# A change to a kernel

A Trainium2 kernel in raw Bass. Each change is traced through the code before it is run; then its result is given, and at the end why.

## The inputs

From the reference program:

~~~python
kernel_name = 'mk_flamingo_gated_d1_seqx_r8_a998d9'
~~~

The reference program's inputs, by name, type and shape:

~~~text
x: float32 [4, 256, 256]
ctx_1024: float32 [4, 256, 128]
g_xattn: float32 [1]
g_ffn: float32 [1]
L0_xattn_in_proj_w: float32 [256, 128]
L0_xattn_conv_w: float32 [256, 4]
L0_xattn_conv_b: float32 [256]
L0_xattn_x_proj_w: float32 [40, 256]
L0_xattn_dt_proj_w: float32 [256, 8]
L0_xattn_dt_proj_b: float32 [256]
L0_xattn_A_log: float32 [256, 16]
L0_xattn_D: float32 [256]
L0_ffn_gate_w: float32 [256, 8]
L0_ffn_w0: float32 [8, 256, 512]
L0_ffn_w1: float32 [8, 256, 512]
L0_ffn_wo: float32 [8, 512, 256]
L0_ffn_decoder_segment_ids: int32 [4, 256]
L0_ffn_decoder_positions: int32 [4, 256]
~~~

## The kernel

This version passes the check below. Parts that the changes do not touch are left out, as marked.

~~~python
from contextlib import ExitStack
import numpy as np
import concourse.bass as bass
from concourse import mybir
F32 = mybir.dt.float32
F32R = mybir.dt.float32r
I32 = mybir.dt.int32
U32 = mybir.dt.uint32
ALU = mybir.AluOpType
ACT = mybir.ActivationFunctionType
AX_X = mybir.AxisListType.X
P = 128
B, L, DX = 4, 256, 256
DM, DI, DS, DC, DR = 128, 256, 16, 4, 8
E, MH, TOPK = 8, 512, 2
TOK = B * L
NBLK = TOK // P
NQ = 2
QB = B // NQ
QT = QB * L
QBLK = QT // P
NT = NQ * DS * 2
SLOTS = (TOK * TOPK - E) // P + E
EPS = 1e-5
# ... lines 25 to 40 stand in the diff
C_RING = 4
def build(nc, x, ctx_1024, g_xattn, g_ffn, in_proj_w, conv_w, conv_b, x_proj_w, dt_proj_w, dt_proj_b,
          A_log, D, gate_w, w0, w1, wo, out):
    stack = ExitStack()
    with stack:
        def sb(name, shape, dt=F32):
            return stack.enter_context(nc.sbuf_tensor(name, shape, dt))
        def sem(name):
# ... lines 49 to 59 left out
        ctx_sb = early_part(NBLK * DM).rearrange("p (t d) -> p t d", t=NBLK)
# ... lines 61 to 90 left out
        xs = sb("xs", [P, NBLK, DX])
        ident = sb("ident", [P, P])
        ones = sb("ones", [P, P])
        scaled_id = sb("scaled_id", [P, P])
        before = sb("before", [P, P])
# ... lines 96 to 106 left out
        stats = sb("stats", [P, 2, NBLK, 6])
        mv = sb("mv", [P, 2, NBLK, 2])
        vare = sb("vare", [P, 2, NBLK])
        std = sb("std", [P, 2, NBLK])
        rstd = sb("rstd", [P, 2, NBLK])
        nmr = sb("nmr", [P, NBLK])
# ... lines 113 to 115 left out
        diag_D = lg[:, DX:2 * DX].rearrange("p (h e) -> p h e", h=2)
        ended = lg[:, 0:SLOTS * E].rearrange("p (s e) -> p s e", e=E)
        gc, gc_gz = sb("gc", [P, 2, E]), sb("gc_gz", [P, 2, E])
        base = sb("base", [P, NBLK, E])
# ... lines 120 to 135 stand in the diff
        tiles = sb("tiles", [P, E])
        tile_end = sb("tile_end", [P, E])
        first_slot = sb("first_slot", [P, E])
        iota_s = sb("iota_s", [P, SLOTS, E])
        iota_c = sb("iota_c", [P, 1, COLS])
# ... lines 141 to 147 stand in the diff
        row_f = sb("row_f", [P, NQ, TOPK, QBLK])
        tile_i = sb("tile_i", [P, NQ, TOPK, QBLK], I32)
        slot_of = sb("slot_of", [P, NQ * TOPK * QBLK])
        spare = sb("spare", [P, COLS])
        y_at = sb("y_at", [P, COLS], U32)
        x_at = sb("x_at", [P, COLS], U32)
        gap = sb("gap", [P, NBLK])
        egap = sb("egap", [P, NBLK])
        eden = sb("eden", [P, NBLK])
        wts = sb("wts", [P, NQ, TOPK, QBLK])
        w_at = sb("w_at", [P, COLS])
# ... lines 159 to 164 left out
        row_hot = overlay("row_hot", [P, NQ * TOPK * QBLK, P], at_states)
        slot_w = overlay("slot_w", [P, 2, NQ * TOPK * QBLK, COLS], at_dA)
        w_hi, w_lo = (overlay(name, [P, NQ * TOPK * QBLK], at_dA + (6 + i) * 512) for i, name in enumerate(("w_hi", "w_lo")))
        slot_id = overlay("slot_id", [P, NQ * TOPK * QBLK, COLS], at_hC + 2 * DX * 4)
# ... lines 169 to 193 left out
        LOGITS, RANKS = ((bank[7], bank[7]), (bank[0], bank[1])), bank[2]
# ... lines 195 to 197 left out
        ld = {n: sem("ld_" + n) for n in ("ctx", "inw", "convw", "small", "x", "gates", "w", "wo")}
        consts = sem("consts")
        tapw_ok, ctxT_ps, ctxT_ok, tapT_ps, tapT_ok = map(sem, ("tapw_ok", "ctxT_ps", "ctxT_ok", "tapT_ps", "tapT_ok"))
        smallT_ps, small_ok, Aexp_ok, Aneg_ok, sel_ok = map(sem, ("smallT_ps", "small_ok", "Aexp_ok", "Aneg_ok", "sel_ok"))
        tanh_ok, stats_ok, std_ok, rstd_ok, zs_ok = map(sem, ("tanh_ok", "stats_ok", "std_ok", "rstd_ok", "zs_ok"))
        inwT_ps_ok, inwT_ok, xi_ps = map(sem, ("inwT_ps_ok", "inwT_ok", "xi_ps"))
        taps_ok = [sem("taps_ok0"), sem("taps_ok1")]
        conv_ps, u_ok, xd_ps, dt_ok, bc_hi, bc_lo, draw_ps, abs_ok, relu_ok, sp_exp_ok, sp_ln_ok, one_plus, rest_ok, base_ok = map(
            sem, ("conv_ps", "u_ok", "xd_ps", "dt_ok", "bc_hi", "bc_lo", "draw_ps", "abs_ok", "relu_ok", "sp_exp_ok", "sp_ln_ok",
                  "one_plus", "rest_ok", "base_ok"))
        delta_ok, du_ok = sem("delta_ok"), sem("du_ok")
        delta_ps, delta_copied, du_pool = map(sem, ("delta_ps", "delta_copied", "du_pool"))
        dec_clear, b_ps, c_ps, c_ok = sem("dec_clear"), sem("b_ps"), sem("c_ps"), sem("c_ok")
        diag_ok, gz_ok, x2_ps, logits_ok = sem("diag_ok"), sem("gz_ok"), sem("x2_ps"), sem("logits_ok")
        exp_done, dbu_done, scan_done, hc_done, y_done = map(sem, ("exp_done", "dbu_done", "scan_done", "hc_done", "y_done"))
        row_f_ok = sem("row_f_ok")
        x_stored, row_hot_ok, slot_id_ok, table_ps, y_at_ok, x_at_ok = map(
            sem, ("x_stored", "row_hot_ok", "slot_id_ok", "table_ps", "y_at_ok", "x_at_ok"))
        x2_ok, stats2_ok, std2_ok, rstd2_ok, xn_ok, logit_ps = map(
            sem, ("x2_ok", "stats2_ok", "std2_ok", "rstd2_ok", "xn_ok", "logit_ps"))
        gc_ok, xT_turned, xT_kept, base_ps, base_kept = map(
            sem, ("gc_ok", "xT_turned", "xT_kept", "base_ps", "base_kept"))
# ... lines 220 to 226 stand in the diff
        x_in = [sem("x_in0"), sem("x_in1")]
        xT_ps, xT_ok, g_ps, u_ps, silu_ok, hid_ok, hidT_ps, hidT_ok, hidT_split, WO_ok, WO_split, y_ps, y_sb = map(
            sem, ("xT_ps", "xT_ok", "g_ps", "u_ps", "silu_ok", "hid_ok", "hidT_ps", "hidT_ok", "hidT_split", "WO_ok", "WO_split",
                  "y_ps", "y_sb"))
        y_out = [sem("y_out0"), sem("y_out1")]
        slot_hot_ok, wts_ok, slot_w_ok, w_at_ps, w_at_ok = map(sem, ("slot_hot_ok", "wts_ok", "slot_w_ok", "w_at_ps", "w_at_ok"))
        stored = sem("stored")
        block = stack.enter_context(nc.Block())
        def whole_part(i):
            w, e, k = SPLITS[i]
            return (W0, W1)[w][:, e, k, :]
        def hi_part(i):
            w, e, k = SPLITS[i]
            return (W0_hi, W1_hi)[w][:, e, k, :]
        def lo_part(i):
            w, e, k = SPLITS[i]
            return (W0_lo, W1_lo)[w][:, e, k, :]
        def delta_and_du(eng, c):
            eng.wait_ge(sp_ln_ok, c + 1)
            eng.wait_ge(base_ok, c + 1)
            eng.tensor_tensor(delta[c], sp_ln[c], sp_rest[c], ALU.add).then_inc(delta_ok, 1)
            eng.wait_ge(delta_ok, c + 1)
            eng.tensor_tensor(du[c], delta[c], u[:, c // 2, c % 2, :], ALU.mult).then_inc(du_ok, 1)
        @block.sync
        def _(sp):
# ... lines 252 to 254 left out
            sp.dma_start(xs[:, :, :], x.rearrange("b (r p) d -> p (b r) d", p=P)).then_inc(ld["x"], 16)
# ... lines 256 to 264 left out
            def store_x2(q):
                sp.wait_ge(x2_ok, (q + 1) * QB)
                sp.dma_start(out[q * QT:(q + 1) * QT, :].rearrange("(t p) d -> p t d", p=P),
                             xs[:, q * QBLK:(q + 1) * QBLK, :]).then_inc(stored, 16)
# ... lines 269 to 272 left out
            sp.wait_ge(hc_done, NT - 1)
            sp.wait_ge(exp_done, NT)
            sp.wait_ge(dbu_done, NT)
            load_WO(0)
            load_WO(1)
            sp.wait_ge(last_hc, 1)
            load_WO(3)
            store_rows(0)
            sp.wait_ge(x2_ps, NQ * QB)
# ... lines 282 to 287 left out
        def _(pool):
            pool.memset(ident[:, :], 0.0).then_inc(consts, 1)
            pool.wait_ge(consts, 1)
            pool.affine_select(out=ident[:, :], in_=ident[:, :], compare_op=ALU.not_equal, fill=1.0, base=0,
                               pattern=[[-1, P]], channel_multiplier=1).then_inc(consts, 1)
            pool.memset(BC[:, :, :].bitcast(F32), 0.0).then_inc(consts, 1)
# ... lines 294 to 303 stand in the diff
                                 (iota_s, [[1, SLOTS], [0, E]])):
                pool.iota(tab[:, :, :], pattern=pattern, base=0, channel_multiplier=0,
                          allow_small_or_imprecise_dtypes=True).then_inc(consts, 1)
            pool.iota(iota_row[:, :], pattern=[[1, P]], base=0, channel_multiplier=0,
                      allow_small_or_imprecise_dtypes=True).then_inc(consts, 1)
            pool.iota(result_id[:, :, :, :], pattern=[[QT, NQ], [0, TOPK], [P, QBLK]], base=1, channel_multiplier=1,
                      allow_small_or_imprecise_dtypes=True).then_inc(consts, 1)
            pool.iota(spare_id[:, :], pattern=[[0, 1]], base=TOK + 1, channel_multiplier=1,
                      allow_small_or_imprecise_dtypes=True).then_inc(consts, 1)
            pool.memset(neg_id[:, :], 0.0).then_inc(neg_ok, 1)
            pool.wait_ge(neg_ok, 1)
            pool.affine_select(out=neg_id[:, :], in_=neg_id[:, :], compare_op=ALU.not_equal, fill=-1.0, base=0,
                               pattern=[[-1, P]], channel_multiplier=1).then_inc(neg_ok, 1)
            def softplus_base(c):
                pool.wait_ge(relu_ok, c + 1)
                pool.wait_ge(rest_ok, c + 1)
                pool.tensor_tensor(sp_rest[c], sp_relu[c], sp_rest[c], ALU.subtract).then_inc(base_ok, 1)
            def drive_input(c):
                pool.wait_ge(delta_copied, c - 1)
                pool.wait_ge(u_ok, 2 * NQ)
                pool.tensor_tensor(du[c], delta[c], u[:, c // 2, c % 2, :], ALU.mult).then_inc(du_pool, 1)
            def lower(i):
                pool.wait_ge(W_hi_ok, i + 1)
                pool.tensor_tensor(lo_part(i), whole_part(i), hi_part(i), ALU.subtract).then_inc(W_lo_pool, 1)
            def times_C(at, end):
                for n in range(at, end):
# ... lines 330 to 334 left out
                    pool.tensor_tensor(hC[:, n % 2, :], states[:, n % RING, :], C_rep[:, pair % C_RING, :], ALU.mult).then_inc(hc_done, 1)
                    if n in SPLIT_AT:
                        lower(SPLIT_AT.index(n))
            softplus_base(0)
            softplus_base(1)
            times_C(0, DU_AT[0])
            drive_input(2)
# ... lines 342 to 355 stand in the diff
            def x_gather(s):
                if s >= 2:
                    pool.wait_ge(xT_ps, s - 1)
                pool.indirect_dma_start(out=x_tile[s % 2], out_offset=None, in_=x_rows,
# ... lines 360 to 363 left out
            for s in range(SLOTS):
# ... lines 365 to 369 left out
                pool.indirect_dma_start(out=out, out_offset=bass.IndirectOffsetOnAxis(ap=y_at[:, s:s + 1], axis=0),
                                        in_=y_tile[s % 2], in_offset=None, compute_op=ALU.add).then_inc(y_out[s % 2], 16)
        @block.scalar
        def _(act):
# ... lines 374 to 379 left out
            for i, gv in enumerate((g_xattn, g_ffn)):
                act.dma_start(gates[:, i:i + 1], gv.rearrange("(a n) -> a n", a=1).to_broadcast((P, 1))).then_inc(ld["gates"], 16)
# ... lines 382 to 388 left out
            act.wait_ge(stats_ok, NBLK * 2 + 1)
            act.activation(std[:, 0, :], vare[:, 0, :], ACT.Sqrt).then_inc(std_ok, 1)
            act.wait_ge(cols_ok, 1)
            def normed(blocks):
                act.wait_ge(rstd2_ok, 2 * (blocks[-1] // QBLK + 1))
                for i in blocks:
                    act.activation(xn[:, i, :], xs[:, i, :], ACT.Identity, bias=nmr[:, i:i + 1],
                                   scale=rstd[:, 1, i:i + 1]).then_inc(xn_ok, 1)
            def x2_out(b):
                act.wait_ge(x2_ps, b + 1)
                act.activation(xs[:, 2 * b:2 * b + 2, :].rearrange("p t d -> p (t d)"), PZ[b % QB][:, :], ACT.Copy).then_inc(x2_ok, 1)
# ... lines 400 to 408 left out
            def base_out(q):
                act.wait_ge(base_ps, q + 1)
                act.activation(base[:, q * QBLK:(q + 1) * QBLK, :].rearrange("p t e -> p (t e)"), PZ[0][:, 0:QBLK * E], ACT.Copy).then_inc(base_kept, 1)
            def upper(i):
                act.activation(hi_part(i), whole_part(i), ACT.Copy).then_inc(W_hi_ok, 1)
# ... lines 414 to 453 left out
            def rows_hi(q):
                act.wait_ge(dt_ok, q + 1)
                act.wait_ge(consts, 3)
                act.activation(BC[0:BC_LO + 2 * DS, q, :], XD[q], ACT.Copy).then_inc(bc_hi, 1)
            def decay(at, end):
                for n in range(at, end):
                    q, pair, h = n // (2 * DS), n // 2, n % 2
                    if n in X_OUT_AT:
                        x_out(X_OUT_AT.index(n))
                    if n in BASE_OUT_AT:
                        base_out(BASE_OUT_AT.index(n))
                    if n in DELTA_AT:
                        delta_out(2 + DELTA_AT.index(n))
                    if n in X2_OUT_AT:
                        x2_out(X2_OUT_AT.index(n))
                    if n in SPLIT_AT:
                        if n == SPLIT_AT[0]:
                            act.wait_ge(ld["w"], 16 * 2 * E)
                        if SPLITS[SPLIT_AT.index(n)] == (0, 0, 0):
# ... lines 473 to 478 stand in the diff
                            act.wait_ge(hc_done, 2 * (pair - C_RING + 1))
                        act.activation(C_rep[:, pair % C_RING, :], BCR[(pair + 1) % 2], ACT.Copy).then_inc(c_ok, 1)
                    act.wait_ge(delta_copied if q else delta_ok, h + 1)
                    if n >= 2:
                        act.wait_ge(scan_done, n - 1)
                    act.activation(DEC[n % 2].rearrange("p (b l) -> p b l", b=QB)[:, :, 1:L],
                                   delta[2 * q + h].rearrange("p (b l) -> p b l", b=QB)[:, :, 1:L],
                                   ACT.Exp, scale=Aneg[:, h, pair % DS:pair % DS + 1]).then_inc(exp_done, 1)
            def root(q):
                act.wait_ge(stats2_ok, (q + 1) * (2 * QBLK + 1))
                act.activation(std[:, 1, q * QBLK:(q + 1) * QBLK], vare[:, 1, q * QBLK:(q + 1) * QBLK], ACT.Sqrt).then_inc(std2_ok, 1)
# ... lines 490 to 517 left out
            decay(13, NT)
            act.wait_ge(exp_done, NT)
            act.activation(scratch[:, :], std[0:1, 0, 0:1], ACT.Sqrt).then_inc(table_set, 1)
# ... lines 521 to 541 stand in the diff
            act.wait_ge(table_set, 1)
            act.activation(scratch[:, :], std[0:1, 0, 0:1], ACT.Silu).then_inc(table_set, 1)
            act.wait_ge(ld["wo"], 16 * E)
# ... lines 545 to 561 left out
            def WO_out(s, i):
# ... lines 563 to 565 left out
                for h in range(2):
                    cut = slice(2 * h, 2 * h + 2)
                    act.activation(WO_hi[i][:, cut, :].rearrange("p k n -> p (k n)"),
                                   WO[:, bass.ds(expert, 1), cut, :].rearrange("p o k n -> p (o k n)"), ACT.Copy).then_inc(WO_ok, 1)
# ... lines 570 to 601 left out
        def _(pe):
            pe.wait_ge(consts, 3)
# ... lines 604 to 650 left out
            def spread_B(pair):
# ... lines 652 to 654 left out
                pe.matmul(BCR[pair % 2], sel[:, pair % DS:pair % DS + 1].to_broadcast((P, P)), BC[:, pair // DS, :], start=True, stop=True).then_inc(b_ps, 1)
            def spread_C(pair):
# ... lines 657 to 659 left out
                pe.matmul(BCR[(pair + 1) % 2], sel[:, DS + pair % DS:DS + pair % DS + 1].to_broadcast((P, P)), BC[:, pair // DS, :], start=True, stop=True).then_inc(c_ps, 1)
            def sum_states(n):
# ... lines 662 to 667 left out
                if n == NT - 1:
                    pe.wait_ge(last_hc, 1)
# ... lines 670 to 672 left out
            def through(at, end):
                for n in range(at, end):
                    ahead = n // 2 + 2
                    if ahead < NT // 2 and n % 2 == 0:
                        spread_C(ahead)
                    sum_states(n)
                    if ahead + 1 < NT // 2 and n % 2 == 0:
                        spread_B(ahead + 1)
# ... lines 681 to 687 left out
            def turn_x(q):
# ... lines 689 to 692 left out
                for k in range(2):
                    for r in range(QBLK):
                        mm = pe.transpose(PZ[k][:, r * P:(r + 1) * P], xs[:, q * QBLK + r, k * P:(k + 1) * P], ident[:, :])
# ... lines 696 to 700 left out
                    for k in range(2):
                        mm = pe.matmul(PZ[0][:, r * E:(r + 1) * E], xT[:, k, r * P:(r + 1) * P], gc[:, k, :], start=(k == 0), stop=(k == 1))
                mm.then_inc(base_ps, 1)
# ... lines 704 to 710 stand in the diff
                    pe.matmul(PZ[r][:, l * DX:(l + 1) * DX], ident[:, :], xs[:, q * QBLK + 2 * r + l, :], start=(l == 0), stop=False)
            def add_gz(q, r):
                pe.wait_ge(gz_ok, 2 * q + 2)
                for l in range(2):
                    for h in range(2):
                        at = l * DX + h * P
                        mm = pe.matmul(PZ[r][:, at:at + P], zs[:, q * QBLK + 2 * r + h, l * P:(l + 1) * P], scaled_id[:, :], start=False, stop=(l == 1 and h == 1))
                mm.then_inc(x2_ps, 1)
            def router(q):
                pe.wait_ge(gc_ok, 3)
                for h in range(2):
                    pe.wait_ge(gz_ok, 2 * q + h + 1)
                    if not q:
                        pe.wait_ge(x2_ok, QB)
                    for r in range(QBLK):
                        at = h * 64 + r * E
                        mm = pe.matmul(LOGITS[q][h][:, at:at + E], zs[:, q * QBLK + 2 * (r // 2) + h, r % 2 * P:(r % 2 + 1) * P],
                                       gc_gz[:, h, :], start=True, stop=True)
# ... lines 729 to 737 stand in the diff
            spread_C(0)
            spread_B(1)
            delta_raw(1)
            spread_C(1)
            spread_B(2)
            through(0, SUM_AT[0] + 1)
            delta_sum(2)
            through(SUM_AT[0] + 1, SUM_AT[1] + 1)
            delta_sum(3)
            through(SUM_AT[1] + 1, TURN_X_AT[0] + 1)
            turn_x(0)
            through(TURN_X_AT[0] + 1, BASE_AT[0] + 1)
            base_logits(0)
            through(BASE_AT[0] + 1, TURN_X_AT[1] + 1)
            turn_x(1)
            through(TURN_X_AT[1] + 1, BASE_AT[1] + 1)
# ... lines 754 to 762 stand in the diff
                at = ADD_GZ_AT[r] + 1
# ... lines 764 to 774 stand in the diff
                if j >= 3:
                    pe.wait_ge(W_lo_act, j - 2)
                pe.matmul(SPLIT[j], ident[:, :], whole_part(i), start=True, stop=False)
                pe.matmul(SPLIT[j], neg_id[:, :], hi_part(i).bitcast(F32), start=False, stop=True).then_inc(W_lo_ps, 1)
            pe.wait_ge(scan_done, NT)
            pe.wait_ge(W_hi_ok, 1)
            router(1)
            for r in range(QB):
                add_gz(1, r)
            pe.wait_ge(dbu_done, NT)
            pe.wait_ge(c_ok, NT // 2)
# ... lines 786 to 788 left out
            pe.wait_ge(logits_ok, 2 * NQ)
            for j in range(3):
                low_part(j)
            for _ in range(WARM):
                pe.matmul(bank[5], ident[:, :], W1_hi[:, 0, 0, :].bitcast(F32), start=True, stop=True)
# ... lines 794 to 803 stand in the diff
            pe.wait_ge(slot_w_ok, 2)
            for j in range(n):
                mm = pe.matmul(bank[5][:, 0:2 * COLS].rearrange("p (i s) -> p i s", i=2), row_hot[:, j, :], slot_w[:, :, j, :], start=(j == 0), stop=(j == n - 1))
# ... lines 807 to 857 left out
            def step(s, i, loaded, turn=True, nxt=True):
# ... lines 859 to 867 left out
            first = expert_of(0)
            x_turn(0, 0, 16)
            pe.wait_ge(W_lo_pool, EARLY + len(POOL_SPLITS))
# ... lines 871 to 888 left out
        def _(dve):
# ... lines 890 to 935 left out
            dve.scalar_tensor_tensor(out=gc[:, :, :], in0=gate_sum.rearrange("p (o e) -> p o e", o=1).to_broadcast((P, 2, E)), scalar=-1.0 / DX,
                                     in1=gate_sb[:, :, :], op0=ALU.mult, op1=ALU.add).then_inc(gc_ok, 1)
            dve.wait_ge(gc_ok, 1)
            dve.tensor_scalar(gc_gz[:, :, :], gc[:, :, :], tg[:, 0:1], None, ALU.mult).then_inc(gc_ok, 1)
            dve.wait_ge(small_ok, 4)
            for h in range(2):
                dve.tensor_scalar(diag_D[:, h, :], ident[:, :], cols[:, 2, h:h + 1], None, ALU.mult).then_inc(diag_ok, 1)
            dve.tensor_scalar(scaled_id[:, :], ident[:, :], tg[:, 0:1], None, ALU.mult).then_inc(gc_ok, 1)
# ... lines 944 to 946 left out
            def rows_lo(q):
                dve.wait_ge(bc_hi, q + 1)
                rows = slice(BC_LO, BC_LO + 2 * DS)
                dve.tensor_tensor(BC[rows, q, :], XD[q][rows, :], BC[rows, q, :], ALU.subtract).then_inc(bc_lo, 1)
            def relu(c):
                dve.wait_ge(draw_ps, c + 1)
                dve.tensor_scalar(sp_relu[c], DRAW[c], cols[:, 1, c % 2:c % 2 + 1], 0.0, ALU.add, ALU.max).then_inc(relu_ok, 1)
            def rounding(c):
                if c < 2:
                    dve.wait_ge(sp_exp_ok, c + 1)
                    dve.tensor_scalar(sp_rest[c], sp_exp[c], 1.0, None, ALU.add).then_inc(one_plus, 1)
                dve.wait_ge(one_plus, c + 1)
                dve.scalar_tensor_tensor(out=sp_rest[c], in0=sp_rest[c] if c < 2 else DRAW[c], scalar=1.0, in1=sp_exp[c],
                                         op0=ALU.subtract, op1=ALU.subtract).then_inc(rest_ok, 1)
# ... lines 961 to 966 left out
            dve.tensor_scalar(Aneg[:, :, :], Aneg[:, :, :], -1.0, None, ALU.mult).then_inc(Aneg_ok, 1)
            rows_lo(1)
            for i in range(2):
                dve.memset(DEC[i].rearrange("p (b l) -> p b l", b=QB)[:, :, 0:1], 0.0).then_inc(dec_clear, 1)
# ... lines 971 to 974 left out
            def drive(n):
# ... lines 976 to 980 left out
                dve.tensor_tensor(states[:, n % RING, :], BCR[pair % 2], du[2 * q + h], ALU.mult).then_inc(dbu_done, 1)
            def scan(n):
                dve.wait_ge(exp_done, n + 1)
                dve.wait_ge(dbu_done, n + 1)
                dve.tensor_tensor_scan(states[:, n % RING, :], DEC[n % 2], states[:, n % RING, :], 0.0,
                                       ALU.mult, ALU.add).then_inc(scan_done, 1)
            def through(at, end):
                for n in range(at, end):
                    if n + 1 < NT:
                        drive(n + 1)
                    scan(n)
            def gated(q, h):
                it = 2 * q + h
                dve.wait_ge(y_done, NT // NQ * q + 2 * DS - 1 + h)
                if it:
# ... lines 996 to 1006 stand in the diff
                dve.wait_ge(stats2_ok, base + QBLK)
                for i in range(q * QBLK, (q + 1) * QBLK):
                    dve.bn_aggr(mv[:, 1, i, :], stats[:, 1, i, :]).then_inc(stats2_ok, 1)
                dve.wait_ge(stats2_ok, base + 2 * QBLK)
                dve.tensor_scalar(vare[:, 1, cut], mv[:, 1, cut, 1], EPS, None, ALU.add).then_inc(stats2_ok, 1)
            def normed(q):
                cut = slice(q * QBLK, (q + 1) * QBLK)
                dve.wait_ge(std2_ok, q + 1)
                dve.reciprocal(rstd[:, 1, cut], std[:, 1, cut]).then_inc(rstd2_ok, 1)
                dve.wait_ge(rstd2_ok, 2 * q + 1)
                dve.scalar_tensor_tensor(out=nmr[:, cut], in0=mv[:, 1, cut, 0], scalar=-1.0, in1=rstd[:, 1, cut],
                                         op0=ALU.mult, op1=ALU.mult).then_inc(rstd2_ok, 1)
            steps = [0]
            def link(ins):
# ... lines 1021 to 1026 stand in the diff
                for h in range(2):
                    dve.wait_ge(logit_ps, 2 * q + h + 1 if q else 2)
                    if h:
                        dve.wait_ge(logits_ok, 2 * q + 1)
# ... lines 1031 to 1123 stand in the diff
            through(9, 11)
            rounding(3)
            through(11, GATE_AT[0])
            gated(0, 0)
            through(GATE_AT[0], GATE_AT[1])
            gated(0, 1)
            through(GATE_AT[1], STATS_AT[0])
            row_stats(0, 0)
            through(STATS_AT[0], STATS_AT[1])
            row_stats(0, 1)
            through(STATS_AT[1], STATS_AT[2])
            variance(0)
            through(STATS_AT[2], LOGITS_AT)
            logits_of(0)
            through(LOGITS_AT, NT)
            dve.wait_ge(c_ok, NT // 2)
            dve.wait_ge(y_done, NT - 2)
            dve.wait_ge(scan_done, NT)
            dve.tensor_tensor(hC[:, 1, :], states[:, (NT - 1) % RING, :], C_rep[:, (NT // 2 - 1) % C_RING, :], ALU.mult).then_inc(last_hc, 1)
            best_two(0)
            gated(1, 0)
            gated(1, 1)
# ... lines 1146 to 1159 stand in the diff
            by_q = lambda t: t[:, :].rearrange("p (q t) -> p q t", q=NQ)
            link(dve.tensor_scalar(wts[:, :, 0, :], by_q(eden), tg[:, 1:2], None, ALU.mult))
            link(dve.tensor_tensor(wts[:, :, 1, :], wts[:, :, 0, :], by_q(egap), ALU.mult))
# ... lines 1163 to 1165 left out
            dve.tensor_tensor(w_lo[:, :], of_wts, w_hi[:, :], ALU.subtract).then_inc(w_lo_ok, 1)
            wide_w = lambda t: t[:, :].bitcast(F32).rearrange("p (n o) -> p n o", o=1).to_broadcast((P, NQ * TOPK * QBLK, COLS))
            hot_w = slot_w[:, 0, :, :].bitcast(F32)
            dve.wait_ge(table_ps, 1)
            link(dve.tensor_scalar(spare[:, :], TABLE[:, 0:COLS], 0.0, spare_id[:, 0:1], ALU.is_equal, ALU.mult))
            dve.scalar_tensor_tensor(out=y_at[:, :], in0=TABLE[:, 0:COLS], scalar=-1.0, in1=spare[:, :],
                                     op0=ALU.add, op1=ALU.add).then_inc(y_at_ok, 1)
            dve.wait_ge(y_at_ok, 1)
            dve.tensor_scalar(x_at[:, :], y_at[:, :], TOK - 1, None, ALU.bitwise_and).then_inc(x_at_ok, 1)
            dve.wait_ge(w_lo_ok, 1)
            dve.tensor_tensor(slot_w[:, 1, :, :], hot_w, wide_w(w_lo), ALU.mult).then_inc(slot_w_ok, 1)
            dve.wait_ge(slot_w_ok, 1)
            dve.tensor_tensor(slot_w[:, 0, :, :], hot_w, wide_w(w_hi), ALU.mult).then_inc(slot_w_ok, 1)
# ... lines 1179 to 1184 left out
            def split_x(s, i):
                dve.wait_ge(xT_ok, s + 1)
                dve.tensor_tensor(xT_lo[i].rearrange("p k t -> p (k t)"), bank[6][:, i * DX:(i + 1) * DX],
                                  xT_hi[i].rearrange("p k t -> p (k t)"), ALU.subtract).then_inc(xT_split, 1)
            def hidden(s, i):
                dve.wait_ge(silu_ok, s + 1)
                dve.wait_ge(u_ps, s + 1)
                dve.tensor_tensor(hid[:, i, :], bank[2 + i][:, :], hid[:, i, :], ALU.mult).then_inc(hid_ok, 1)
            def split_hidT(s, i):
                dve.wait_ge(hidT_ok, s + 1)
                dve.tensor_tensor(hidT_lo[:, :, :].rearrange("p k t -> p (k t)"), bank[4 + i],
                                  hidT_hi[:, :, :].rearrange("p k t -> p (k t)"), ALU.subtract).then_inc(hidT_split, 1)
            def split_WO(s, i):
                expert = dve.value_load(slot_tab[0:1, bass.ds(s, 1)], min_val=0, max_val=E - 1)
                for h in range(2):
                    cut = slice(2 * h, 2 * h + 2)
                    dve.wait_ge(WO_ok, 2 * s + h + 1)
                    dve.tensor_tensor(WO_lo[i][:, cut, :].rearrange("p k n -> p (k n)"),
                                      WO[:, bass.ds(expert, 1), cut, :].rearrange("p o k n -> p (o k n)"),
                                      WO_hi[i][:, cut, :].rearrange("p k n -> p (k n)"), ALU.subtract).then_inc(WO_split, 1)
            split_x(0, 0)
            dve.wait_ge(w_at_ps, 1)
            dve.tensor_copy(w_at[:, :], bank[5][:, 0:COLS]).then_inc(w_at_ok, 1)
            dve.wait_ge(w_at_ok, 1)
            dve.tensor_tensor(w_at[:, :], w_at[:, :], bank[5][:, COLS:2 * COLS], ALU.add).then_inc(w_at_ok, 1)
# ... lines 1210 to 1241 left out
~~~

## The check

Each version is built for the chip and then run in the instruction-level simulator with its race detector on. The run must end, and the outputs must be finite and agree with the reference within bounds. A version can fail by a data race, a semaphore race, a deadlock, NaN or inf, wrong values, a read of memory that it has not written, or a refusal by the build. The simulator fills memory that was never written with NaN and refuses most reads of bytes that still belong to an earlier tile. The race detector takes semaphore waits and drains, with what follows from them, as order. Queue order serves between TensorE's matmuls and transposes, except in the row-tile case below; on another engine it does not order a compute instruction's write after an earlier compute instruction's read, whatever the distance. It also counts as data races, when nothing orders them, two engines on one PSUM bank and 32-partition quadrant, reads included; two matmuls from different row tiles of one tiling mode into one bank and quadrant; and two Pool instructions in which different Q7 cores both read or both write the same 16 partitions, the cores being counted from each operand's start partition. A wait on an engine's compute instruction covers its earlier compute instructions. Most reads of SBUF or PSUM bytes last written under another tensor's name are refused, padding included.

## Change 1, to the kernel above

~~~diff
--- before.py
+++ after.py
@@ -25,16 +25,18 @@
 GATE_AT = (34, 35)
 SUM_AT, DELTA_AT, DU_AT = (14, 17), (20, 23), (22, 25)
 TURN_X_AT, X_OUT_AT, BASE_AT, BASE_OUT_AT = (24, 36), (29, 41), (30, 42), (35, 47)
-ADD_X_AT, ADD_GZ_AT, X2_OUT_AT = ((48, 49), (61, 62)), (50, 51), (55, 56)
+ADD_X_AT, ADD_GZ_AT, X2_OUT_AT = (48, 49), (50, 51), (55, 56)
+ADD_NEXT_AT = 59
 ROUTER_AT, LOGITS_AT, STATS_AT = 57, 60, (56, 57, 59)
 UNROLL = 6
 WARM = 1
 SPLITS = tuple((w, e, k) for w, experts in ((1, range(6)), (0, range(E)), (1, range(6, E))) for e in experts for k in range(2))
 SPLIT_AT = tuple(range(4, 58, 3))
 EARLY = len(SPLIT_AT)
-POOL_SPLITS = tuple(range(EARLY, EARLY + 5)) + (EARLY + 10,)
-DVE_SPLITS = (EARLY + 5,) + tuple(range(EARLY + 11, len(SPLITS)))
-PE_SPLITS = tuple(range(EARLY + 6, EARLY + 10))
+UPPER_AT = (56, 57, 59, 60, 62)
+POOL_SPLITS = tuple(range(EARLY, EARLY + 4)) + tuple(range(EARLY + 9, EARLY + 12))
+PE_SPLITS = tuple(range(EARLY + 5, EARLY + 9))
+DVE_SPLITS = (EARLY + 4,) + tuple(range(EARLY + 12, len(SPLITS)))
 COLS = SLOTS + SLOTS % 2
 BC_HI, BC_LO = 32, 64
 RING = 4
@@ -120,16 +122,14 @@
         logits = sb("logits", [P, NBLK, E])
         top = sb("top", [P, NBLK, 8])
         topi = sb("topi", [P, NBLK, 8], U32)
-        topf = sb("topf", [P, NBLK, TOPK])
         iota_e = sb("iota_e", [P, QBLK, E])
         result_id = sb("result_id", [P, NQ, TOPK, QBLK])
         iota_row = sb("iota_row", [P, P])
         spare_id = sb("spare_id", [P, 1])
         hot = sb("hot", [P, NQ, TOPK, QBLK, E])
-        mask = sb("mask", [P, NQ, QBLK, E])
-        rank = sb("rank", [P, NQ, QBLK, E])
+        mask = sb("mask", [P, E, NBLK])
+        rank = sb("rank", [P, NBLK, E])
         carry = sb("carry", [P, E, NBLK])
-        blocksum = sb("blocksum", [P, E, NBLK])
         upto = sb("upto", [P, E, NBLK])
         iota_k = sb("iota_k", [P, E, NBLK])
         over = sb("over", [P, E, NBLK])
@@ -141,7 +141,6 @@
         slot_f = sb("slot_f", [P, SLOTS])
         slot_tab = sb("slot_tab", [P, SLOTS], I32)
         picked = sb("picked", [P, NQ, TOPK, QBLK, E])
-        first_of = sb("first_of", [P, NQ * TOPK * QBLK, E])
         rank_f = sb("rank_f", [P, NQ, TOPK, QBLK])
         rank_i = sb("rank_i", [P, NQ, TOPK, QBLK], I32)
         row_i = sb("row_i", [P, NQ, TOPK, QBLK], I32)
@@ -220,7 +219,7 @@
         route, mask_ok, rank_ps, egap_ok, slots_ok = map(
             sem, ("route", "mask_ok", "rank_ps", "egap_ok", "slots_ok"))
         W_hi_ok, W_lo_pool, W_lo_dve, xT_split = map(sem, ("W_hi_ok", "W_lo_pool", "W_lo_dve", "xT_split"))
-        W_lo_ps, W_lo_act, last_hc, pool_rows = map(sem, ("W_lo_ps", "W_lo_act", "last_hc", "pool_rows"))
+        W_lo_ps, W_lo_act, last_hc, mask_sum = map(sem, ("W_lo_ps", "W_lo_act", "last_hc", "mask_sum"))
         w_hi_ok, w_lo_ok = sem("w_hi_ok"), sem("w_lo_ok")
         gap_ok, cols_ok, table_set = sem("gap_ok"), sem("cols_ok"), sem("table_set")
         neg_ok = sem("neg_ok")
@@ -294,10 +293,10 @@
             pool.wait_ge(consts, 2)
             pool.tensor_tensor(sel[:, :], ident[:, BC_HI:BC_HI + 2 * DS], ident[:, BC_LO:BC_LO + 2 * DS], ALU.add).then_inc(sel_ok, 1)
             pool.memset(ones[:, :], 1.0).then_inc(consts, 1)
-            pool.memset(before[:, :], 1.0).then_inc(consts, 1)
+            pool.memset(before[:, :], 0.0).then_inc(consts, 1)
             pool.memset(carry[:, :, :], 1.0).then_inc(consts, 1)
             pool.wait_ge(consts, 6)
-            pool.affine_select(out=before[:, :], in_=before[:, :], compare_op=ALU.is_gt, fill=0.0, base=0,
+            pool.affine_select(out=before[:, :], in_=before[:, :], compare_op=ALU.is_gt, fill=-1.0, base=0,
                                pattern=[[1, P]], channel_multiplier=-1).then_inc(consts, 1)
             pool.memset(carry[:, :, 0:1], 0.0).then_inc(consts, 1)
             for tab, pattern in ((iota_e, [[0, QBLK], [1, E]]), (iota_c, [[0, 1], [1, COLS]]), (iota_k, [[0, E], [P, NBLK]]),
@@ -342,14 +341,10 @@
             times_C(DU_AT[0], DU_AT[1])
             drive_input(3)
             times_C(DU_AT[1], NT - 1)
-            for i in POOL_SPLITS[:5]:
+            for i in POOL_SPLITS[:4]:
                 lower(i)
             pool.wait_ge(row_f_ok, 1)
-            for k in range(TOPK):
-                for t in range(QBLK):
-                    pool.tensor_scalar(row_hot[:, (TOPK + k) * QBLK + t, :], iota_row[:, :], row_f[:, 1, k, t:t + 1], None,
-                                       ALU.is_equal).then_inc(pool_rows, 1)
-            for i in POOL_SPLITS[5:]:
+            for i in POOL_SPLITS[4:]:
                 lower(i)
             pool.wait_ge(x_stored, 16 * NQ)
             pool.wait_ge(x_at_ok, 1)
@@ -473,6 +468,8 @@
                             act.wait_ge(delta_copied, 2)
                             act.wait_ge(one_plus, 2 * NQ)
                         upper(SPLIT_AT.index(n))
+                    if n in UPPER_AT:
+                        upper(EARLY + UPPER_AT.index(n))
                     if h == 0:
                         act.wait_ge(c_ps, pair + 1)
                         if pair >= C_RING:
@@ -521,21 +518,17 @@
             root(0)
             act.wait_ge(b_ps, NT // 2)
             act.wait_ge(c_ps, NT // 2)
-            for i in range(EARLY, EARLY + 3):
-                upper(i)
             normed(range(QBLK))
-            for i in range(EARLY + 3, EARLY + 7):
-                upper(i)
             x2_out(2)
             x2_out(3)
-            for i in range(EARLY + 7, EARLY + 10):
-                upper(i)
-            for i in range(EARLY + 10, len(SPLITS)):
+            for i in range(EARLY + len(UPPER_AT), EARLY + 9):
                 upper(i)
             root(1)
             normed(range(QBLK, NBLK))
             act.wait_ge(gap_ok, 1)
             act.activation(egap[:, :], gap[:, :], ACT.Exp).then_inc(egap_ok, 1)
+            for i in range(EARLY + 9, len(SPLITS)):
+                upper(i)
             for j in range(len(PE_SPLITS)):
                 act.wait_ge(W_lo_ps, j + 1)
                 act.activation(lo_part(PE_SPLITS[j]), SPLIT[j], ACT.Copy).then_inc(W_lo_act, 1)
@@ -704,7 +697,8 @@
             def add_x(q, r):
                 if q:
                     pe.wait_ge(x2_ok, r + 1)
-                    pe.wait_ge(logits_ok, 2)
+                    if r:
+                        pe.wait_ge(logits_ok, 2)
                 else:
                     pe.wait_ge(base_kept, NQ)
                 for l in range(2):
@@ -729,9 +723,10 @@
                     mm.then_inc(logit_ps, 1)
             def ranks():
                 pe.wait_ge(mask_ok, 1)
-                m = mask[:, :, :, :].rearrange("p q t e -> p (q t e)")
-                pe.matmul(RANKS[:, 0:NBLK * E], before[:, :], m, start=True, stop=True)
-                pe.matmul(RANKS[:, 64:64 + NBLK * E], ones[:, :], m, start=True, stop=True).then_inc(rank_ps, 1)
+                pe.matmul(RANKS[:, 0:E * NBLK], before[:, :], mask[:, :, :].rearrange("p e t -> p (e t)"), start=True, stop=False)
+                pe.wait_ge(mask_sum, 1)
+                pe.matmul(RANKS[:, 0:E * NBLK], ones[:, :], upto[:, :, :].rearrange("p e t -> p (e t)"), start=False, stop=False)
+                pe.matmul(RANKS[:, E * NBLK:E * NBLK + E], ones[:, :], upto[:, :, NBLK - 1], start=False, stop=True).then_inc(rank_ps, 1)
             pe.wait_ge(sel_ok, 1)
             pe.wait_ge(consts, 7)
             spread_B(0)
@@ -754,9 +749,9 @@
             base_logits(1)
             at = BASE_AT[1] + 1
             for r in range(QB):
-                through(at, ADD_X_AT[0][r] + 1)
+                through(at, ADD_X_AT[r] + 1)
                 add_x(0, r)
-                at = ADD_X_AT[0][r] + 1
+                at = ADD_X_AT[r] + 1
             for r in range(QB):
                 through(at, ADD_GZ_AT[r] + 1)
                 add_gz(0, r)
@@ -764,11 +759,10 @@
             through(at, ROUTER_AT + 1)
             router(0)
             at = ROUTER_AT + 1
-            for r in range(QB):
-                through(at, ADD_X_AT[1][r] + 1)
-                add_x(1, r)
-                at = ADD_X_AT[1][r] + 1
-            through(at, NT)
+            through(at, ADD_NEXT_AT + 1)
+            add_x(1, 0)
+            through(ADD_NEXT_AT + 1, NT)
+            add_x(1, 1)
             def low_part(j):
                 i = PE_SPLITS[j]
                 pe.wait_ge(W_hi_ok, i + 1)
@@ -794,10 +788,8 @@
             pe.wait_ge(slot_id_ok, 1)
             n = NQ * TOPK * QBLK
             for j in range(n):
-                if j == 0:
-                    pe.wait_ge(row_hot_ok, 1)
-                if j >= n // NQ:
-                    pe.wait_ge(pool_rows, j - n // NQ + 1)
+                if j % 4 == 0:
+                    pe.wait_ge(row_hot_ok, j // 4 + 1)
                 mm = pe.matmul(TABLE[:, 0:COLS], row_hot[:, j, :], slot_id[:, j, :], start=(j == 0), stop=(j == n - 1))
             mm.then_inc(table_ps, 1)
             low_part(3)
@@ -996,11 +988,12 @@
                     dve.wait_ge(gz_ok, it)
                 zh = zs[:, :, :].rearrange("p (r h) l -> p h r l", h=2)[:, h, 2 * q:2 * q + 2, :]
                 dve.tensor_tensor(zh, PY[:, h, :].rearrange("p (r l) -> p r l", r=QB), zh, ALU.mult).then_inc(gz_ok, 1)
+            def row_stat(i):
+                dve.wait_ge(x2_ok, i // 2 + 1)
+                dve.bn_stats(stats[:, 1, i, :], xs[:, i, :]).then_inc(stats2_ok, 1)
             def row_stats(q, r):
-                b = q * QB + r
-                dve.wait_ge(x2_ok, b + 1)
-                for i in range(2 * b, 2 * b + 2):
-                    dve.bn_stats(stats[:, 1, i, :], xs[:, i, :]).then_inc(stats2_ok, 1)
+                for i in range(q * QBLK + 2 * r, q * QBLK + 2 * r + 2):
+                    row_stat(i)
             def variance(q):
                 base = q * (2 * QBLK + 1)
                 cut = slice(q * QBLK, (q + 1) * QBLK)
@@ -1021,6 +1014,12 @@
                 ins.then_inc(route, 1)
                 steps[0] += 1
                 dve.wait_ge(route, steps[0])
+            def mark(ins):
+                ins.then_inc(route, 1)
+                steps[0] += 1
+                return steps[0]
+            def need(step):
+                dve.wait_ge(route, step)
             def logits_of(q):
                 cut = slice(q * QBLK, (q + 1) * QBLK)
                 dve.wait_ge(base_kept, q + 1)
@@ -1031,93 +1030,81 @@
                     dve.tensor_tensor(logits[:, cut, :].rearrange("p t e -> p (t e)"), LOGITS[q][h][:, h * 64:h * 64 + QBLK * E],
                                       (logits if h else base)[:, cut, :].rearrange("p t e -> p (t e)"), ALU.add).then_inc(logits_ok, 1)
             def best_two(q):
-                cut = slice(q * QBLK, (q + 1) * QBLK)
                 dve.wait_ge(logits_ok, 2 * q + 2)
-                for r in range(QBLK):
-                    ins = dve.max(top[:, q * QBLK + r, :], logits[:, q * QBLK + r, :])
-                    if r < QBLK - 1:
-                        ins.then_inc(route, 1)
-                        steps[0] += 1
-                link(ins)
-                for r in range(QBLK):
-                    ins = dve.max_index(topi[:, q * QBLK + r, :], top[:, q * QBLK + r, :], logits[:, q * QBLK + r, :])
-                    if r < QBLK - 1:
-                        ins.then_inc(route, 1)
-                        steps[0] += 1
-                link(ins)
-                link(dve.tensor_copy(topf[:, cut, :], topi[:, cut, 0:TOPK]))
-            def chosen_two():
+                for r in range(q * QBLK, (q + 1) * QBLK):
+                    found = mark(dve.max(top[:, r, :], logits[:, r, :]))
+                need(found)
+                for r in range(q * QBLK, (q + 1) * QBLK):
+                    found = mark(dve.max_index(topi[:, r, :], top[:, r, :], logits[:, r, :]))
+                return found
+            def chosen_two(found):
                 which = iota_e[:, :, :].rearrange("p (o t) e -> p o t e", o=1).to_broadcast((P, NQ, QBLK, E))
+                need(found)
                 for k in range(TOPK):
-                    ins = dve.tensor_tensor(hot[:, :, k, :, :], which, topf[:, :, k:k + 1].rearrange("p (q t) o -> p q t o", q=NQ).to_broadcast((P, NQ, QBLK, E)), ALU.is_equal)
-                    if k == 0:
-                        ins.then_inc(route, 1)
-                        steps[0] += 1
-                link(ins)
-                dve.tensor_tensor(mask[:, :, :, :], hot[:, :, 0, :, :], hot[:, :, 1, :, :], ALU.add).then_inc(mask_ok, 1)
+                    chosen = mark(dve.tensor_tensor(hot[:, :, k, :, :], which, topi[:, :, k:k + 1].rearrange("p (q t) o -> p q t o", q=NQ).to_broadcast((P, NQ, QBLK, E)), ALU.is_equal))
+                need(chosen)
+                dve.tensor_tensor(mask[:, :, :].rearrange("p e (q t) -> p q t e", q=NQ), hot[:, :, 0, :, :], hot[:, :, 1, :, :], ALU.add).then_inc(mask_ok, 1)
+                dve.wait_ge(mask_ok, 1)
+                dve.tensor_tensor_scan(upto[:, :, :].rearrange("p e t -> p (e t)"), carry[:, :, :].rearrange("p e t -> p (e t)"),
+                                       mask[:, :, :].rearrange("p e t -> p (e t)"), 0.0, ALU.mult, ALU.add).then_inc(mask_sum, 1)
             def lower(parts):
                 for i in parts:
                     dve.wait_ge(W_hi_ok, i + 1)
                     dve.tensor_tensor(lo_part(i), whole_part(i), hi_part(i), ALU.subtract).then_inc(W_lo_dve, 1)
-            def mark(ins):
-                ins.then_inc(route, 1)
-                steps[0] += 1
-                return steps[0]
-            def need(step):
-                dve.wait_ge(route, step)
-            def rows_hot(q):
-                n = TOPK * QBLK
-                rf = row_f[:, q, :, :].rearrange("p k t -> p (k t)").rearrange("p (n o) -> p n o", o=1).to_broadcast((P, n, P))
-                ri = iota_row[:, :].rearrange("p (o r) -> p o r", o=1).to_broadcast((P, n, P))
+            def rows_hot(j):
+                rf = row_f[:, :, :, :].rearrange("p q k t -> p (q k t)")[:, 4 * j:4 * j + 4].rearrange("p (n o) -> p n o", o=1).to_broadcast((P, 4, P))
+                ri = iota_row[:, :].rearrange("p (o r) -> p o r", o=1).to_broadcast((P, 4, P))
                 dve.wait_ge(row_f_ok, 1)
-                dve.tensor_tensor(row_hot[:, q * n:(q + 1) * n, :], ri, rf, ALU.is_equal).then_inc(row_hot_ok, 1)
+                dve.tensor_tensor(row_hot[:, 4 * j:4 * j + 4, :], ri, rf, ALU.is_equal).then_inc(row_hot_ok, 1)
             def places():
+                n = NQ * TOPK * QBLK
                 dve.wait_ge(rank_ps, 1)
-                dve.wait_ge(consts, 15)
-                n = NQ * TOPK * QBLK
-                of_n = lambda t: t[:, :, :, :].rearrange("p q k t -> p (q k t)")
-                rk = rank[:, :, :, :].rearrange("p q t e -> p (q t) e")
-                link(dve.tensor_copy(blocksum[:, :, :], RANKS[:, 64:64 + NBLK * E].rearrange("p (t e) -> p e t", e=E)))
-                link(dve.tensor_tensor_scan(upto[:, :, :].rearrange("p e t -> p (e t)"), carry[:, :, :].rearrange("p e t -> p (e t)"),
-                                            blocksum[:, :, :].rearrange("p e t -> p (e t)"), 0.0, ALU.mult, ALU.add))
-                before_block = mark(dve.tensor_tensor(blocksum[:, :, :], upto[:, :, :], blocksum[:, :, :], ALU.subtract))
-                cnt = upto[:, :, NBLK - 1:NBLK].to_broadcast((P, E, NBLK))
-                exceeded = mark(dve.tensor_tensor(over[:, :, :], cnt, iota_k[:, :, :], ALU.is_gt))
-                need(before_block)
-                ranked = mark(dve.tensor_tensor(rk, RANKS[:, 0:NBLK * E].rearrange("p (t e) -> p t e", e=E), blocksum[:, :, :].rearrange("p e t -> p t e"), ALU.add))
+                dve.wait_ge(consts, 16)
+                count = RANKS[:, E * NBLK:E * NBLK + E].rearrange("p (e o) -> p e o", o=1).to_broadcast((P, E, NBLK))
+                exceeded = mark(dve.tensor_tensor(over[:, :, :], count, iota_k[:, :, :], ALU.is_gt))
+                row_stat(6)
                 need(exceeded)
                 tiled = mark(dve.tensor_reduce(tiles[:, :], over[:, :, :], AX_X, ALU.add))
-                normed(1)
-                need(ranked)
-                for k in range(TOPK):
-                    chosen = mark(dve.tensor_tensor(picked[:, :, k, :, :], hot[:, :, k, :, :], rank[:, :, :, :], ALU.mult))
+                row_stat(7)
                 need(tiled)
                 ends = mark(dve.tensor_tensor_scan(tile_end[:, :], ones[:, 0:E], tiles[:, :], 0.0, ALU.mult, ALU.add))
-                need(chosen)
-                summed = mark(dve.tensor_reduce(of_n(rank_f), picked[:, :, :, :, :].rearrange("p q k t e -> p (q k t) e"), AX_X, ALU.add))
+                dve.wait_ge(stats2_ok, 2 * QBLK + 1 + QBLK)
+                dve.bn_aggr(mv[:, 1, 4, :], stats[:, 1, 4, :]).then_inc(stats2_ok, 1)
                 need(ends)
                 starts = mark(dve.tensor_tensor(first_slot[:, :], tile_end[:, :], tiles[:, :], ALU.subtract))
+                dve.bn_aggr(mv[:, 1, 5, :], stats[:, 1, 5, :]).then_inc(stats2_ok, 1)
+                need(starts)
+                placed = mark(dve.scalar_tensor_tensor(out=rank[:, :, :].rearrange("p t e -> p e t"), in0=first_slot[:, :].rearrange("p (e o) -> p e o", o=1).to_broadcast((P, E, NBLK)),
+                                                       scalar=float(P), in1=RANKS[:, 0:E * NBLK].rearrange("p (e t) -> p e t", e=E), op0=ALU.mult, op1=ALU.add))
+                dve.bn_aggr(mv[:, 1, 6, :], stats[:, 1, 6, :]).then_inc(stats2_ok, 1)
+                need(placed)
+                at_all = rank[:, :, :].rearrange("p (q t) e -> p q (t e)", q=NQ)
+                for k in range(TOPK):
+                    chosen = mark(dve.tensor_tensor(picked[:, :, k, :, :].rearrange("p q t e -> p q (t e)"), hot[:, :, k, :, :].rearrange("p q t e -> p q (t e)"), at_all, ALU.mult))
+                dve.bn_aggr(mv[:, 1, 7, :], stats[:, 1, 7, :]).then_inc(stats2_ok, 1)
+                need(chosen)
+                summed = mark(dve.tensor_reduce(rank_f[:, :, :, :].rearrange("p q k t -> p (q k t)"), picked[:, :, :, :, :].rearrange("p q k t e -> p (q k t) e"), AX_X, ALU.add))
+                dve.wait_ge(stats2_ok, 2 * QBLK + 1 + 2 * QBLK)
+                dve.tensor_scalar(vare[:, 1, QBLK:], mv[:, 1, QBLK:, 1], EPS, None, ALU.add).then_inc(stats2_ok, 1)
+                need(summed)
+                whole = mark(dve.tensor_copy(rank_i[:, :, :, :], rank_f[:, :, :, :]))
+                need(whole)
+                in_tile = mark(dve.tensor_scalar(row_i[:, :, :, :], rank_i[:, :, :, :], P - 1, None, ALU.bitwise_and))
+                slots = mark(dve.tensor_scalar(tile_i[:, :, :, :], rank_i[:, :, :, :], P.bit_length() - 1, None, ALU.logical_shift_right))
+                need(in_tile)
+                dve.tensor_copy(row_f[:, :, :, :], row_i[:, :, :, :]).then_inc(row_f_ok, 1)
+                need(slots)
+                link(dve.tensor_copy(slot_of[:, :], tile_i[:, :, :, :].rearrange("p q k t -> p (q k t)")))
+                wide = lambda t: t.rearrange("p (n o) -> p n o", o=1).to_broadcast((P, n, COLS))
+                dve.tensor_tensor(slot_w[:, 0, :, :], iota_c[:, :, :].to_broadcast((P, n, COLS)), wide(slot_of[:, :]), ALU.is_equal).then_inc(slot_hot_ok, 1)
+                rows_hot(0)
+                dve.wait_ge(slot_hot_ok, 1)
+                dve.tensor_tensor(slot_id[:, :, :], slot_w[:, 0, :, :].bitcast(F32), wide(result_id[:, :, :, :].rearrange("p q k t -> p (q k t)")), ALU.mult).then_inc(slot_id_ok, 1)
+                for j in range(1, 4):
+                    rows_hot(j)
+                normed(1)
                 dve.wait_ge(rstd2_ok, 2 * NQ)
                 dve.tensor_tensor(gap[:, :], gap[:, :], rstd[:, 1, :], ALU.mult).then_inc(gap_ok, 1)
-                need(summed)
-                whole = mark(dve.tensor_copy(rank_i[:, :, :, :], rank_f[:, :, :, :]))
-                need(starts)
-                hot_n = hot[:, :, :, :, :].rearrange("p q k t e -> p (q k t) e")
-                first = mark(dve.tensor_tensor(first_of[:, :, :], hot_n, first_slot[:, :].rearrange("p (o e) -> p o e", o=1).to_broadcast((P, n, E)), ALU.mult))
-                need(whole)
-                in_tile = mark(dve.tensor_scalar(row_i[:, :, :, :], rank_i[:, :, :, :], P - 1, None, ALU.bitwise_and))
-                before_it = mark(dve.tensor_scalar(tile_i[:, :, :, :], rank_i[:, :, :, :], P.bit_length() - 1, None, ALU.logical_shift_right))
-                need(first)
-                slots = mark(dve.tensor_reduce(slot_of[:, :], first_of[:, :, :], AX_X, ALU.add))
-                need(before_it)
-                before_it = mark(dve.tensor_copy(rank_f[:, :, :, :], tile_i[:, :, :, :]))
-                dve.tensor_copy(row_f[:, :, :, :], row_i[:, :, :, :]).then_inc(row_f_ok, 1)
-                need(max(slots, before_it))
-                link(dve.tensor_tensor(slot_of[:, :], slot_of[:, :], of_n(rank_f), ALU.add))
-                wide = lambda t: t.rearrange("p (n o) -> p n o", o=1).to_broadcast((P, n, COLS))
-                dve.tensor_tensor(slot_w[:, 0, :, :], iota_c[:, :, :].to_broadcast((P, n, COLS)), wide(slot_of[:, :]), ALU.is_equal).then_inc(slot_hot_ok, 1)
-                dve.wait_ge(slot_hot_ok, 1)
-                dve.tensor_tensor(slot_id[:, :, :], slot_w[:, 0, :, :].bitcast(F32), wide(of_n(result_id)), ALU.mult).then_inc(slot_id_ok, 1)
             drive(0)
             through(0, 9)
             rounding(2)
@@ -1146,14 +1133,10 @@
             normed(0)
             lower(DVE_SPLITS[:1])
             logits_of(1)
-            best_two(1)
-            chosen_two()
+            chosen_two(best_two(1))
             link(dve.tensor_tensor(gap[:, :], top[:, :, 1], top[:, :, 0], ALU.subtract))
             row_stats(1, 0)
-            row_stats(1, 1)
-            variance(1)
             places()
-            rows_hot(0)
             dve.wait_ge(egap_ok, 1)
             link(dve.tensor_scalar(eden[:, :], egap[:, :], 1.0, None, ALU.add))
             link(dve.reciprocal(eden[:, :], eden[:, :]))
~~~

### Trace

1. Hunks in order.
   - Constants: `ADD_X_AT` becomes one pair, `ADD_NEXT_AT` and `UPPER_AT` are new, and the three split tuples are re-cut.
   - Buffers: `topf`, `blocksum` and `first_of` go; `mask` becomes [P, E, NBLK] and `rank` [P, NBLK, E].
   - Semaphores: `pool_rows` goes, `mask_sum` comes.
   - Pool constants: `before` is filled with 0.0, then -1.0.
   - Pool tail: the `row_hot` loop goes, and the slices move from 5 to 4.
   - Scalar: `upper` calls move into `decay` and behind `egap`.
   - PE: `add_x` wait; `ranks` becomes three matmuls in bank 2; `add_x(1, r)` moves; `row_hot_ok` is waited in fours.
   - DVE: `row_stat`, `best_two`, `chosen_two`, `rows_hot(j)` and `places` are rewritten, with `dve.wait_ge(consts, 16)` in the last.
   - DVE tail: `row_stats(1, 1)`, `variance(1)` and `rows_hot(0)` leave the main sequence.

2. Splits. `SPLIT_AT` is 4, 7, ..., 55, which is 18 entries, so `EARLY` = 18. `SPLITS` has 12 + 16 + 4 = 32. Pool takes 18-21 and 27-29, DVE takes 22, 30, 31, and PE takes 23-26. Each of 18-31 appears once.

3. `upper` order. `W_hi_ok` counts in index order. `decay` does 0-17 up to n = 55, then 18-22 at n = 56, 57, 59, 60, 62. Next come `range(23, 27)` and finally `range(27, 32)`. The count i + 1 is therefore honest for each reader. Do the destinations of 18-22 overlay something still live at n = 56? They are `W0_hi` parts of experts 3 to 5. The overlay lines are left out, so this remains open. The printed wait at (0, 0, 0) covers `delta_copied` and `one_plus` only.

4. `before`. The select keeps 0 where j - p > 0 and writes -1 elsewhere. The first matmul gives minus the sum of mask over p >= j. The scan, with `carry` 0 at each first block, makes `upto` the running sum over blocks. Ones times `upto` gives all tokens through block t. The sum is earlier blocks plus p < j, the exclusive rank wanted.

5. The written bits in bank 2. Matmul one has `start=True` on columns 0:64 and clears the bank's bits, as the Trainium skill's PSUM page states. Matmul two adds on 0:64. Matmul three has `start=False` on 64:72, where the bits are clear, so it overwrites with the counts. `upto[:, :, NBLK - 1]` is a step-8 read of fp32, shape [128, 8]. It is ordered by `pe.wait_ge(mask_sum, 1)`.

6. DVE chain before `places`. `best_two` marks four `max` and waits for the last, then four `max_index`, whose last step is returned. `need(found)` precedes both `hot` writes, and `need(chosen)` precedes `mask`. `dve.wait_ge(mask_ok, 1)` precedes the scan. `topi` is U32 against fp32 `iota_e`; VectorE converts integers to fp32, and values up to 7 are exact.

7. Statistics counts. Quarter 0 leaves `stats2_ok` at 4 + 4 + 1 = 9. `row_stats(1, 0)` makes 11, and `row_stat(6)` and `row_stat(7)` make 13. The wait is 2*4 + 1 + 4 = 13. Four `bn_aggr` reach 17 against a wait of 9 + 8 = 17. `vare` makes 18, which is what `root(1)` waits for. These counts agree.

8. `row_hot_ok`. n = 16. PE waits at j = 0, 4, 8, 12 for 1, 2, 3, 4. `rows_hot(0)` to `rows_hot(3)` give four increments in order, each covering rows 4j to 4j + 3. No printed wait on `pool_rows` remains.

9. Now the constants wait. `places` has `dve.wait_ge(consts, 16)` where the old body had 15. Who increments `consts`? On Pool:
   - `ident` memset: 1; its select: 2; `BC` memset: 3.
   - `sel` goes to `sel_ok`, not `consts`.
   - `ones`: 4; `before` memset: 5; `carry` memset: 6. This agrees with `pool.wait_ge(consts, 6)`.
   - `before` select: 7, which is what `pe.wait_ge(consts, 7)` needs.
   - `carry[:, :, 0:1]`: 8.
   - Loop over `iota_e`, `iota_c`, `iota_k`, `iota_s`: 9, 10, 11, 12.
   - `iota_row`: 13; `result_id`: 14; `spare_id`: 15.
   The following `neg_id` instructions increment `neg_ok`.

10. Could a sixteenth come from elsewhere? The Pool constant section is printed without a gap from the `ident` memset to `neg_id`, and the diff adds no `then_inc(consts, 1)`. The old value 15 equals the whole sum, so the count agrees with the passing code. Another engine's early increment would let waits such as 3, 6 and 7 be met by different instructions, which the race detector would reject in the passing version. A late increment in an omitted line cannot be excluded by print, but nothing printed suggests one.

11. Consequence. `consts` stops at 15. DVE stands at the second line of `places`, after `rank_ps`. Thus `row_f_ok` never rises and Pool stops at `pool.wait_ge(row_f_ok, 1)`. `stats2_ok` stays at 11, so Scalar stops in `root(1)`. `slot_id_ok` never rises, so PE stops before `TABLE`. No other path releases DVE.

12. Remaining places. Does the new `ranks` form a cycle of its own? DVE issues `mask_sum` before it waits on `rank_ps`, so no. `add_x(1, 0)` needs `x2_ok` 1, from `x2_out` at n = 55, before PE reaches 59. `add_x(1, 1)` needs `logits_ok` 2, which DVE gives from `logits_of(0)` at 60. Scalar's `upper(27)` waits for `gap_ok`, while Pool's later splits wait for that `upper`. `gap_ok` needs only DVE and `root(1)`, so this order would be sound if DVE moved.

13. In `places`, each marked value is used only after its `need`: `exceeded`, `tiled`, `ends`, `starts`, `placed`, `chosen`, `summed`, `whole`, `in_tile`, `slots`. The `scalar_tensor_tensor` has one PSUM tensor input, which is legal. Rank plus 128 times first slot splits into row and slot by the mask and the shift. The arithmetic is sound and the fault is only the wait.

14. Weighing. The wait for 16 on a semaphore whose printed increments total 15 stops the run on every schedule. The open point of step 3 (where `W0_hi` lies) is only possible and rests on unseen lines. The forecast is a hang at `dve.wait_ge(consts, 16)`.

Verdict before the run: it deadlocks (chance of passing: 4 in 100).

### Result

The version deadlocked.

~~~text
DeadlockException: Deadlock detected!
simulate(): machine quiescent with 29 timeline(s) still parked — deadlock:
  core 0 I-109: parked on SemWait { wait: SyncWait { sync_type: semaphore, id: 172, ant_name: Some("xn_ok"), wait_mode: sem_ge_imm, wait_value: Some(8), wait_reg: None }, receive_overhead_ns: 0 }
  core 0 I-1100: parked on SemWait { wait: SyncWait { sync_type: semaphore, id: 169, ant_name: Some("stats2_ok"), wait_mode: sem_ge_imm, wait_value: Some(18), wait_reg: None }, receive_overhead_ns: 8 }
  core 0 I-2005: parked on SemWait { wait: SyncWait { sync_type: semaphore, id: 164, ant_name: Some("slot_id_ok"), wait_mode: sem_ge_imm, wait_value: Some(1), wait_reg: None }, receive_overhead_ns: 12 }
[cut]
~~~

## Trying a fix

Steps 9 to 11 found this fault. The cut message shows its dependants: `stats2_ok` 18 is Scalar's `root(1)`, `xn_ok` 8 follows it, and `slot_id_ok` 1 is PE before `TABLE`. The repair must ask `consts` for its reachable total, 15, which still covers `spare_id`.

~~~diff
--- before.py
+++ after.py
@@ -1060,5 +1060,5 @@
                 n = NQ * TOPK * QBLK
                 dve.wait_ge(rank_ps, 1)
-                dve.wait_ge(consts, 16)
+                dve.wait_ge(consts, 15)
                 count = RANKS[:, E * NBLK:E * NBLK + E].rearrange("p (e o) -> p e o", o=1).to_broadcast((P, E, NBLK))
                 exceeded = mark(dve.tensor_tensor(over[:, :, :], count, iota_k[:, :, :], ALU.is_gt))
~~~

Pool's printed increments of `consts` end at 15, so DVE can go on to `vare`, `row_f_ok` and `slot_id_ok`, which free Scalar, Pool and PE. The wait still covers all tables that `places` reads. The rewritten arithmetic and counts were recounted and agree. The remaining risk is a fault hidden so far, most likely in the unprinted overlays of `W0_hi`, written earlier through `UPPER_AT`, or in `row_hot`, now written by DVE alone. Chance of passing: 80 in 100.

The patched version passed the check.

The run confirms that the printed total of 15 is enough to end the run, and the check finds no second fault; the patched version was not run on a chip. The patch cures the fault: the wait for 15 still asks for every printed increment of `consts`, adds no order, and gives up no part of the change. The code shows no other place to mend. The overlays named in the forecast raised no fault.

## Why change 1 failed

The rule comes from the code: a wait above the total of all increments is never met, whatever the schedule. Before the change the same wait asked for 15, exactly the total, which the constant section reaches at `spare_id`. A chip would hang too (not run), since the Trainium skill's page on debugging hangs names unsatisfiable semaphore waits as a cause.

The trace in hindsight. The forecast of the trace was right, and for the right cause. Steps 9 and 11 decided it, and their counts and consequences hold. Step 11 misplaces the wait by a line: `dve.wait_ge(consts, 16)` is the second wait of `places` but the third line of its body, after `n = NQ * TOPK * QBLK`. The "Quarter 0" of step 7 is half of the blocks, since `NQ = 2`; its sums are right. The result settles the doubt of step 10: the deadlock, and the pass after a repair of one number, leave no room for a sixteenth increment that could have reached this wait. Step 3 left open where `W0_hi` lies, resting on left-out lines; the patched version keeps those early `upper` calls, and the check found no fault there. The sums of steps 4, 5, 7 and 8 stand unchanged in the patched version.

To carry over. When a change raises the value of a semaphore wait or takes away an increment, count every increment of that semaphore and compare the total with the value waited for. A wait for more than the total can never be met.
